# A change to a kernel

A Trainium2 kernel in raw Bass. Each change is traced through the code before it is run; then its result is given, and at the end why.

## The inputs

From the reference program:

~~~python
kernel_name = 'mk_gnn_preln_d4_gnn_r64_570b59'
~~~

The reference program's inputs, by name, type and shape:

~~~text
x: float32 [100000, 64]
src: int32 [25000]
dst: int32 [25000]
edge_attr_32: float32 [25000, 32]
L0_gnn_W_msg_w: float32 [64, 160]
L0_gnn_W_msg_b: float32 [64]
L0_gnn_W_w: float32 [128, 160]
L0_gnn_W_b: float32 [128]
L0_gnn_a: float32 [128, 1]
L1_gnn_fc_w: float32 [64, 64]
L1_gnn_fc_b: float32 [64]
L2_gnn_W1: float32 [64, 64]
L2_gnn_b1: float32 [64]
L2_gnn_W2: float32 [64, 64]
L2_gnn_b2: float32 [64]
L3_gnn_W1: float32 [64, 64]
L3_gnn_b1: float32 [64]
L3_gnn_W2: float32 [64, 64]
L3_gnn_b2: float32 [64]
~~~

## The kernel

This version passes the check below. Parts that the changes do not touch are left out, as marked.

~~~python
from contextlib import ExitStack
import concourse.bass as bass
from concourse import mybir
from concourse.alu_op_type import AluOpType as ALU
F32 = mybir.dt.float32
F16 = mybir.dt.float16
I32 = mybir.dt.int32
ACT = mybir.ActivationFunctionType
P = 128
N = 100000
E = 25000
F = 64
EF = 32
TILES = -(-E // P)
EPAD = TILES * P
GT = 4
GROUPS = TILES // GT
W = GT * P
# ... lines 19 to 21 left out
HALF = TILES // 2
# ... lines 23 to 28 left out
class Step:
    def __init__(self, h, off):
        self.h, self.off = h, off
    def at(self, c=0):
        return self.h * UNROLL + (self.off + c)
    def back(self, lag):
        return Step(self.h, self.off - lag)
    def ring(self, r):
        return self.off % r
    def turn(self, r):
        return self.h * (UNROLL // r) + self.off // r
def need(eng, sem, value, cap=None):
    if isinstance(value, int):
        if value <= 0:
            return
        if cap is not None:
            value = min(value, cap)
    eng.wait_ge(sem, value)
def pool_need(eng, s, sem, value):
# ... lines 48 to 50 left out
    eng.sem_inc(s["passed"], 1)
def pipeline(eng, n, parts):
    most = max(lag for lag, _ in parts)
    def slot(h, off, check):
        for lag, fn in parts:
            if not check or 0 <= off - lag < n:
                fn(Step(h, off - lag))
    head = -(-(most + UNROLL + 1) // UNROLL) * UNROLL
    tail = n // UNROLL * UNROLL
    for t in range(head):
        slot(0, t, True)
    with eng.Fori(head // UNROLL, tail // UNROLL) as h:
        for j in range(UNROLL):
            slot(h, j, False)
    for t in range(tail, n + most):
        slot(0, t, True)
def build(nc, A, out):
    with ExitStack() as top:
        def sb(name, shape, dt=F32, ctx=top):
            return ctx.enter_context(nc.sbuf_tensor(name, shape, dt))
        def dram(name, shape, dt=F32):
            return nc.dram_tensor(name, shape, dt).ap()
        bank = [top.enter_context(nc.psum_tensor(f"bank{i}", [P, 512], F32)) for i in range(8)]
        C = dict(
            ident=sb("ident", [P, P]), center=sb("center", [P, P]), mean=sb("mean", [P, P]),
# ... lines 76 to 78 left out
            take_sum=sb("take_sum", [P, F]),
            src=sb("src_i", [P, TILES], I32), dst=sb("dst_i", [P, TILES], I32),
            scat=sb("scat_i", [P, TILES], I32), slot=sb("slot_i", [P, TILES], I32),
            slotf=sb("slot_f", [P, TILES]), oscale=sb("oscale", [P, TILES]))
# ... lines 83 to 91 stand in the diff
            res=[dram(f"res{i}", (F, EPAD)) for i in range(3)],
            own=[dram(f"self{i}", (F, EPAD)) for i in range(4)],
            h3=dram("h3_cols", (F, EPAD)))
        K = dict(nc=nc, A=A, out=out, bank=bank, C=C, D=D, sb=sb)
        with ExitStack() as ctx:
            hist = index_phase(K, ctx)
            table_phase(K, ctx, hist)
# ... lines 99 to 103 left out
        for stage in "BCDEF":
            edge_phase(K, stage)
def sems(nc, ctx, prefix, names):
    def made(name, keys):
        return {k: one(f"{prefix}_{name}{k}", ctx, nc) for k in keys}
    out = {}
    for name, _, ring in (n.partition(":") for n in names.split()):
        if ring == "n":
            out[name] = made(name, (1, 2, 3))
        elif ring:
            out[name] = made(name, range(int(ring)))
        else:
            out[name] = one(f"{prefix}_{name}", ctx, nc)
    return out
def one(name, ctx, nc):
    sem = nc.alloc_semaphore(name)
    ctx.phase_sems.append(sem)
    return sem
class Phase:
    def __init__(self, nc):
        self.nc, self.buffers, self.phase_sems = nc, ExitStack(), []
    def enter_context(self, buffer):
        return self.buffers.enter_context(buffer)
# ... lines 127 to 133 left out
def index_phase(K, outer):
    nc, A, C, D, bank = K["nc"], K["A"], K["C"], K["D"], K["bank"]
# ... lines 136 to 140 left out
    with Phase(nc) as ctx:
        def sb(name, shape, dt=F32):
            return ctx.enter_context(nc.sbuf_tensor(name, shape, dt))
# ... lines 144 to 164 left out
        s = sems(nc, ctx, "ix", "cleared loaded weights pool v pe evac rows")
        mark = {}
        with nc.Block() as block:
            NW = 9 + 8 + 10
            @block.vector
            def _(v):
# ... lines 171 to 189 left out
                link(v.tensor_tensor(C["center"][:, :], C["center"][:, :], C["ident"][:, :], ALU.add))
# ... lines 191 to 196 left out
                v.wait_ge(s["loaded"], 9 * 16)
                link(v.tensor_copy(ef[:, :, :], ed[:, :, :]))
                same, last = q[:, 0, :], q[:, 1, :]
# ... lines 200 to 246 left out
            def _(g):
                g.memset(C["ident"][:, :], 0.0).then_inc(s["pool"], 1)
                g.wait_ge(s["pool"], 1)
                g.affine_select(out=C["ident"][:, :], in_=C["ident"][:, :], compare_op=ALU.not_equal, fill=1.0,
                                base=0, pattern=[[-1, P]], channel_multiplier=1).then_inc(s["pool"], 1)
                g.iota(io[:, :], pattern=[[1, LO]], base=0, channel_multiplier=0).then_inc(s["pool"], 1)
                g.iota(tn[:, :], pattern=[[P, TILES]], base=P, channel_multiplier=0).then_inc(s["pool"], 1)
                g.iota(pn[:, :], pattern=[[0, 1]], base=0, channel_multiplier=1).then_inc(s["pool"], 1)
            @block.sync
            def _(sp):
                def load(dst_ap, src_ap, sem=s["weights"]):
                    sp.dma_start(dst_ap, src_ap).then_inc(sem, 16)
                sp.wait_ge(s["cleared"], 1)
                full = (HALF - 1) * 256
# ... lines 261 to 278 left out
                for tile_, name in ((wm, "L0_gnn_W_msg_w"), (ww, "L0_gnn_W_w")):
                    load(tile_[:, 0:F], A[name][:, 0:F])
                    load(tile_[:, F:96], A[name][:, 2 * F:160])
                    load(tile_[:, 96:160], A[name][:, F:2 * F])
                load(wb[:, :], A["L0_gnn_W_b"].rearrange("(f o) -> f o", o=1))
                load(a_col[:, :], A["L0_gnn_a"])
                load(fcw[:, :], A["L1_gnn_fc_w"])
                load(C["fc"][F:F + 1, :], A["L1_gnn_fc_b"].rearrange("(o f) -> o f", o=1), s["rows"])
# ... lines 287 to 295 stand in the diff
                pe.matmul(bank[0][0:1, 0:HALF], q[:, 4, 255:256], C["ident"][0:HALF, 0:HALF], start=True, stop=True)
                pe.matmul(bank[0][0:1, 128:128 + HALF], q[:, 3, 255:256], C["ident"][0:HALF, 0:HALF],
                          start=True, stop=True).then_inc(s["pe"], 1)
# ... lines 299 to 301 left out
                for i, a in enumerate((ef[:, 0, :], ef[:, 1, :], q[:, 2, :], q[:, 1, :])):
                    for j in range(2):
                        last = pe.transpose(bank[2 + i][:, 128 * j:128 * j + HALF], a[:, 128 * j:128 * j + P],
                                            C["ident"][0:HALF, 0:HALF])
                last.then_inc(s["pe"], 1)
                pe.wait_ge(s["v"], mark["a"])
                pe.wait_ge(s["weights"], NW * 16)
# ... lines 309 to 321 left out
def table_phase(K, outer, H):
    nc, A, C, D, bank = K["nc"], K["A"], K["C"], K["D"], K["bank"]
    with Phase(nc) as ctx:
        def sb(name, shape, dt=F32):
            return ctx.enter_context(nc.sbuf_tensor(name, shape, dt))
# ... lines 327 to 336 left out
        ring = sb("x_ring", [P, 2, GT * F])
        idx_ring = sb("x_idx_ring", [P, 2, GT], I32)
        s = sems(nc, ctx, "tb", "hot counted v rooted stored indexed gathered:2 kept:2 passed")
        with nc.Block() as block:
# ... lines 341 to 375 left out
            def _(pe):
                def count(g):
                    k = g.ring(R)
                    first = isinstance(g.at(), int) and g.at() == 0
                    final = isinstance(g.at(), int) and g.at() == TILES - 1
                    pe.wait_ge(s["hot"], g.at(1))
                    for m in range(2):
# ... lines 383 to 387 left out
                        last = pe.matmul(bank[2 + m][0:HALF, :], d_h2[:, k, part], d_lo[:, k, :], start=False,
# ... lines 389 to 395 left out
            def _(sp):
                def keep(g):
# ... lines 398 to 412 left out
def unit_phase(K, kind):
    nc, A, C, D, bank = K["nc"], K["A"], K["C"], K["D"], K["bank"]
# ... lines 415 to 418 left out
    with Phase(nc) as ctx:
        def sb(name, r, shape=W, dt=F32):
            return ctx.enter_context(nc.sbuf_tensor(f"{kind}_{name}", [P, r, shape], dt))
        x_in, xT, h1, x2, h2, res = sb("x_in", 4), sb("xT", 2), sb("h1", 2), sb("x2", 4), sb("h2", 2), sb("res", 2)
        act2, x3, h3, act3, y, x4, rows = (sb("act2", 2), sb("x3", 4), sb("h3", 2), sb("act3", 2), sb("y", 1),
                                           sb("x4", 2), sb("rows", 2))
        square, std, rstd = (sb(a, 3) for a in ("square", "std", "rstd"))
# ... lines 426 to 452 left out
        with nc.Block() as block:
            @block.sync
            def _(sp):
                def load(g):
# ... lines 457 to 460 left out
                def keep(i):
# ... lines 462 to 482 left out
                parts = [(0, load)] + [keep(i) for i in range(len(kept))]
# ... lines 484 to 498 left out
            def _(pe):
                def turn(g):
                    pe.wait_ge(s["loaded"][g.ring(4)], g.turn(4) * 16 + 16)
                    need(pe, s["xT"], g.at(), n)
                    for j in range(GT):
                        last = pe.transpose(bank[0][:, j * P:j * P + P], x_in[:, g.ring(4), j * P:j * P + P],
                                            C["ident"][:, :])
                    last.then_inc(s["turned"], 1)
                def center(i, src, ready, r):
# ... lines 508 to 513 left out
                def variance(i):
# ... lines 515 to 538 left out
                def turn_back(g):
                    pe.wait_ge(s["x4"], g.at(1))
                    need(pe, s["out_rows"], g.at())
                    for j in range(GT):
                        last = pe.transpose(bank[7][:, j * P:j * P + P], x4[:, g.ring(2), j * P:j * P + P],
                                            C["ident"][:, :])
                    last.then_inc(s["outT"], 1)
                parts = [variance(1)]
# ... lines 547 to 556 left out
            def _(act_):
# ... lines 558 to 565 left out
                def squares(i):
# ... lines 567 to 578 left out
                def deviation(i):
# ... lines 580 to 585 left out
                def relu(i):
# ... lines 587 to 598 left out
                parts = [log_var(1)]
# ... lines 600 to 607 left out
            def _(v):
                reads = {1: bool(convs), 2: True, 3: node}
                def normalise(i):
                    def part(g):
# ... lines 612 to 618 left out
                        if i == 1 and convs:
# ... lines 620 to 622 left out
                            v.tensor_tensor(x2[:, g.ring(4), :], xT[:, g.ring(2), :], h1[:, g.ring(2), :],
                                            ALU.add).then_inc(s["x2"], 1)
                        if i == 2:
# ... lines 626 to 628 left out
                            v.tensor_tensor(res[:, g.ring(2), :], x2[:, g.ring(4), :], h2[:, g.ring(2), :],
                                            ALU.add).then_inc(s["res"], 1)
                    return NORM_LAG[i], part
                def layer2(g):
                    v.wait_ge(s["conv2"][2], g.at(1))
                    v.wait_ge(s["res"], g.at(1))
# ... lines 635 to 637 left out
                    v.scalar_tensor_tensor(x3[:, g.ring(4), :], bank[6][:, :], C["bias"][:, 1:2],
                                           res[:, g.ring(2), :], ALU.add, ALU.add).then_inc(s["x3"], 1)
                def layer3(g):
# ... lines 641 to 643 left out
                    v.scalar_tensor_tensor(y[:, 0, :], bank[6][:, :], C["bias"][:, 3:4], h3[:, g.ring(2), :],
                                           ALU.add, ALU.add).then_inc(s["y"], 1)
# ... lines 646 to 648 left out
                    v.scalar_tensor_tensor(x4[:, g.ring(2), :], y[:, 0, :], 0.0, x3[:, g.ring(4), :],
                                           ALU.max, ALU.add).then_inc(s["x4"], 1)
                parts = [normalise(1)]
# ... lines 652 to 656 left out
def gather(s, eng, table, rows, idx, ring, idx_ring, per, width, reader, count):
    def fetch(g):
        k = g.ring(2)
        pool_need(eng, s, reader[k], g.turn(2) * count)
        eng.tensor_copy(idx_ring[:, k, 0:per], idx[:, bass.ds(g.at() * per, per)]).then_inc(s["indexed"], 1)
        pool_need(eng, s, s["indexed"], g.at(1))
        for j in range(per):
            eng.indirect_dma_start(
                out=ring[:, k, j * width:(j + 1) * width], out_offset=None, in_=table,
                in_offset=bass.IndirectOffsetOnAxis(ap=idx_ring[:, k, j:j + 1], axis=0),
                bounds_check=rows - 1, oob_is_err=False).then_inc(s["gathered"][k], 16)
    pipeline(eng, TILES // per, [(0, fetch)])
    for k in range(2):
        eng.wait_ge(s["gathered"][k], (TILES // per - k + 1) // 2 * 16 * per)
def look_up(K, s, eng, ring, idx_ring):
    C = K["C"]
    def fetch(g):
        k = g.ring(2)
        pool_need(eng, s, s["copied"], g.at(-1) * 2)
        eng.tensor_copy(idx_ring[:, k, :], C["src"][:, bass.ds(g.at() * GT, GT)]) \
            .then_inc(s["indexed"], 1)
# ... lines 678 to 683 left out
    def copy(g):
# ... lines 685 to 687 left out
        eng.tensor_copy(C["slotf"][:, bass.ds(g.at() * GT, GT)], got[:, :, 0]).then_inc(s["copied"], 1)
        eng.tensor_copy(C["oscale"][:, bass.ds(g.at() * GT, GT)], got[:, :, 1]).then_inc(s["copied"], 1)
    pipeline(eng, GROUPS, [(0, fetch), (1, copy)])
def mask_phase(K):
    nc, C, D, bank = K["nc"], K["C"], K["D"], K["bank"]
    with Phase(nc) as ctx:
        loc = ctx.enter_context(nc.sbuf_tensor("loc", [P, 2, TILES], F32))
        turned = ctx.enter_context(nc.sbuf_tensor("mask_rows", [HALF, 3, 2, P], F32))
        s = sems(nc, ctx, "mk", "made turned copied stored")
        with nc.Block() as block:
            @block.vector
            def _(v):
# ... lines 700 to 702 left out
                v.tensor_tensor(loc[:, 1, :], loc[:, 0, :], C["oscale"][:, :], ALU.mult).then_inc(s["made"], 1)
                v.wait_ge(s["turned"], 1)
                for i in range(3):
                    last = v.tensor_copy(turned[:, i, :, :].rearrange("p j c -> p (j c)"), bank[i][0:HALF, 0:2 * P])
                last.then_inc(s["copied"], 1)
            @block.tensor
            def _(pe):
                pe.wait_ge(s["made"], 2)
                for i, a in enumerate((loc[:, 0, :], loc[:, 1, :], C["oscale"][:, :])):
                    for j in range(2):
                        last = pe.transpose(bank[i][0:HALF, j * P:j * P + P], a[:, j * HALF:(j + 1) * HALF],
                                            C["ident"][:, :])
                last.then_inc(s["turned"], 1)
# ... lines 716 to 722 stand in the diff
def pair_cols(pairs, g):
    return pairs[bass.ds(g.at() * (GT // 2), GT // 2), :, :].rearrange("q (h f) n -> f (q h) n", h=2)
def cols(a, g):
    return a[:, bass.ds(g.at() * W, W)]
def spread(row, g, partitions):
    return row[:, bass.ds(g.at() * W, W)].broadcast_to([partitions, W])
def attention_phase(K):
    nc, A, C, D, bank = K["nc"], K["A"], K["C"], K["D"], K["bank"]
    n = GROUPS
    with Phase(nc) as ctx:
        def sb(name, p, r, w=W):
            return ctx.enter_context(nc.sbuf_tensor(f"at_{name}", [p, r, w], F32))
        feat, xd, hd, same = sb("feat", P, 4), sb("xd", F, 4), sb("hd", F, 4), sb("same", P, 4)
        edge_in = sb("edge_in", P, 4, GT * 64)
        seam, z, logit, peak = sb("seam", P, 2), sb("z", P, 2), sb("logit", P, 2), sb("peak", P, 2, W + 1)
        da, db = sb("da", P, 2), sb("db", P, 2)
# ... lines 739 to 745 stand in the diff
                 "turned rows res_stored:2 rows_stored:2 pe_passed")
        with nc.Block() as block:
            @block.sync
            def _(sp):
                def load(g):
# ... lines 751 to 756 left out
                    def get(dst, src):
                        sp.dma_start(dst, src).then_inc(s["loaded"][k], 16)
# ... lines 759 to 768 left out
                    else:
                        get(e[:, :, 0:EF],
                            A["edge_attr_32"][bass.ds(g.at() * W, W), :].rearrange("(t p) f -> p t f", p=P))
                def load_x(g):
                    k = g.ring(4)
                    need(sp, s["x1"], g.at(-3), n)
                    sp.dma_start(xd[:, k, :].rearrange("p (t c) -> p t c", c=P), pair_cols(D["dst_pairs"][0], g)) \
                        .then_inc(s["loaded_x"][k], 16)
                def keep(g):
# ... lines 778 to 788 stand in the diff
            def loaded(g):
                return g.turn(4) * 64 + (80 if isinstance(g.at(), int) and g.at() == n - 1 else 64)
            @block.gpsimd
# ... lines 792 to 794 left out
            def _(pe):
                def turn_edges(g):
                    k = g.ring(4)
                    pe.wait_ge(s["loaded"][k], loaded(g))
                    need(pe, s["edge_copied"], g.at())
                    pe.sem_inc(s["pe_passed"], 1)
                    for t in range(GT):
                        last = pe.matmul(bank[0][64:P, t * P:t * P + P], edge_in[:, k, t * 64:t * 64 + 64],
                                         C["ident"][:, :], start=True, stop=True)
                    last.then_inc(s["edge_turned"], 1)
                def logits(g):
# ... lines 806 to 810 left out
                    pe.matmul(bank[1][:, :], C["v_d"][:, :], hd[:, k, :], start=False, stop=True).then_inc(s["logits"], 1)
                def mix(g):
                    k = g.ring(2)
                    pe.wait_ge(s["total"], g.at(1))
                    need(pe, s["agg"], g.at())
                    pe.sem_inc(s["pe_passed"], 1)
                    pe.matmul(bank[2][0:F, :], C["wm_se"][:, :], total[0:96, k, :], start=True, stop=True)
                    pe.matmul(bank[3][0:F, :], C["take_sum"][:, :], total[:, k, :], start=True, stop=True)
                    pe.matmul(bank[4][0:F, :], C["wm_d"][:, :], hd[:, g.ring(4), :], start=True, stop=True) \
                        .then_inc(s["mixed"], 1)
                def center(g):
# ... lines 822 to 828 stand in the diff
                    need(pe, s["std"], g.at())
                    pe.sem_inc(s["pe_passed"], 1)
                    pe.matmul(bank[6][0:F, :], C["mean"][0:F, 0:F], square[:, g.ring(2), :], start=True, stop=True) \
                        .then_inc(s["var"], 1)
                def turn(g):
                    pe.wait_ge(s["h1"], g.at(1))
                    need(pe, s["rows"], g.at())
                    pe.sem_inc(s["pe_passed"], 1)
                    for t in range(GT):
# ... lines 838 to 844 stand in the diff
                def copy_edges(g):
                    act.wait_ge(s["edge_turned"], g.at(1))
                    need(act, s["part"], g.at(-3), n)
                    need(act, s["logits"], g.at(-3), n)
                    act.activation(feat[F:P, g.ring(4), :], bank[0][F:P, :], ACT.Copy).then_inc(s["edge_copied"], 1)
                def bias_logits(g):
                    act.wait_ge(s["logits"], g.at(1))
# ... lines 852 to 854 left out
                def weights(g):
# ... lines 856 to 862 left out
                def invert_sum(g):
# ... lines 864 to 868 left out
                    act.activation(inv[:, k, :], lnsum[:, k, :], ACT.Exp, scale=-1.0).then_inc(s["inv"], 1)
                def relu_agg(g):
# ... lines 871 to 873 left out
                    act.activation(relu[:, k, :], agg[:, k, :], ACT.Relu, bias=C["bias"][0:F, 4:5]).then_inc(s["relu"], 1)
                def squares(g):
                    act.wait_ge(s["centered"], g.at(1))
                    need(act, s["var"], g.at(-1), n)
                    act.activation(square[:, g.ring(2), :], bank[5][0:F, :], ACT.Square).then_inc(s["squared"], 1)
                def deviation(g):
                    k = g.ring(2)
                    act.wait_ge(s["var"], g.at(1))
                    act.activation(std[:, k, :], bank[6][0:F, :], ACT.Ln, bias=C["eps"][0:F, 0:1]).then_inc(s["std"], 1)
                    act.wait_ge(s["std"], g.at(1))
                    need(act, s["h1"], g.at(-1), n)
                    act.activation(rstd[:, k, :], std[:, k, :], ACT.Exp, scale=-0.5).then_inc(s["rstd"], 1)
                def copy_rows(g):
# ... lines 887 to 894 stand in the diff
                    k = g.ring(2)
                    v.wait_ge(s["relu"], g.at(1))
# ... lines 897 to 903 stand in the diff
                    need(v, s["total"], g.at(-1), n)
                    v.tensor_tensor(part[:, k, :], feat[:, g.ring(4), :], weight[:, k, :], ALU.mult) \
                        .then_inc(s["part"], 1)
# ... lines 907 to 909 left out
                    need(v, s["total"], g.at())
                    first = isinstance(g.at(), int) and g.at() == 0
                    v.tensor_tensor_scan(total[:, k, :], decay[:, k, :], part[:, k, :],
                                         0.0 if first else total[:, 1 - k, W - 1:W], ALU.mult, ALU.add) \
                        .then_inc(s["total"], 1)
                def maxima(g):
                    k = g.ring(2)
                    first = isinstance(g.at(), int) and g.at() == 0
# ... lines 918 to 927 left out
                    else:
                        v.tensor_copy(peak[:, k, 0:1], peak[:, 1 - k, W:W + 1]).then_inc(s["peak_in"], 1)
# ... lines 930 to 938 left out
                    v.tensor_tensor(da[:, k, :], seam[:, k, :], peak[:, k, 0:W], ALU.add).then_inc(s["da"], 1)
                    v.wait_ge(s["da"], g.at(1))
                    v.tensor_tensor(da[:, k, :], da[:, k, :], peak[:, k, 1:W + 1], ALU.subtract).then_inc(s["dd"], 1)
                def divide(g):
# ... lines 943 to 945 left out
                    v.tensor_tensor(scaled[:, k, :], bank[2][0:F, :], inv[:, k, :], ALU.mult).then_inc(s["scaled"], 1)
                    v.wait_ge(s["scaled"], g.at(1))
                    need(v, s["relu"], g.at(-1), n)
                    v.tensor_tensor(agg[:, k, :], bank[4][0:F, :], scaled[:, k, :], ALU.add).then_inc(s["agg"], 1)
                def normalise(g):
                    k = g.ring(2)
                    v.wait_ge(s["rstd"], g.at(1))
                    need(v, s["turned"], g.at(-1), n)
                    need(v, s["res"], g.at(-1), n)
                    v.scalar_tensor_tensor(h1[:, k, :], bank[5][0:F, :], 0.0, rstd[:, k, :], ALU.max, ALU.mult) \
# ... lines 956 to 968 stand in the diff
    i = "BCDEF".index(stage)
    first, mid, norm, last = stage == "B", stage in "CE", stage in "BD", stage == "F"
    KR = F + 1 if first else F
    weight = C["fc"][:, :] if first else C["wconv"][0:F, i - 1, 0:F]
    bias = None if first else C["bias"][0:F, i - 1:i]
    with Phase(nc) as ctx:
        def sb(name, p, r, w=W, dt=F32):
# ... lines 976 to 993 stand in the diff
        kept = [] if last else [(hs, s["hs"], D["own"][i])]
        if first:
            kept.append((res, s["res"], D["res"][1]))
        if stage == "D":
            kept.append((h, s["h"], D["h3"]))
        def kept_free(eng, g):
            if kept:
                need(eng, s["kept"][g.ring(2)], g.turn(2) * (16 * len(kept)))
        with nc.Block() as block:
            @block.sync
            def _(sp):
                def load(g):
                    k = g.ring(4)
# ... lines 1007 to 1025 stand in the diff
                    if norm:
                        get(base[:, k, :], cols(D["res"][0 if first else 1], g))
# ... lines 1028 to 1033 stand in the diff
                        sp.wait_ge(made, g.at(1))
                        sp.dma_start(cols(at, g), buf[:, k, :]).then_inc(s["kept"][k], 16)
                def keep_x(g):
                    k = g.ring(4)
                    sp.wait_ge(s["x"], g.at(1))
                    sp.dma_start(cols(D["res"][2], g), x[:, k, :]).then_inc(s["kept_x"][k], 16)
                def keep_rows(g):
                    k = g.ring(2)
# ... lines 1042 to 1049 stand in the diff
                if not last:
                    for k in range(2):
                        sp.wait_ge(s["kept"][k], (n - k + 1) // 2 * 16 * len(kept))
                        sp.wait_ge(s["rows_stored"][k], (n - k + 1) // 2 * 16)
            def loaded(g):
                return g.turn(4) * (16 * NL) + 16 * NL
            @block.gpsimd
            def _(gp):
                def fetch(g):
                    k = g.ring(2)
                    pool_need(gp, s, s["gs"] if first else s["turned"], g.at(-1))
                    gp.tensor_copy(idx_ring[:, k, :], C["slot"][:, bass.ds(g.at() * GT, GT)]).then_inc(s["indexed"], 1)
                    pool_need(gp, s, s["indexed"], g.at(1))
                    for j in range(GT):
                        gp.indirect_dma_start(
                            out=ring[:, k, j * F:(j + 1) * F], out_offset=None, in_=D["rows"][i],
                            in_offset=bass.IndirectOffsetOnAxis(ap=idx_ring[:, k, j:j + 1], axis=0),
                            bounds_check=EPAD, oob_is_err=False).then_inc(s["gathered"][k], 16)
                def send(g):
                    k = g.ring(2)
                    pool_need(gp, s, s["sent"][k], g.turn(2) * (16 * GT))
                    gp.tensor_copy(sent_idx[:, k, :], C["scat"][:, bass.ds(g.at() * GT, GT)]).then_inc(s["sent_indexed"], 1)
                    pool_need(gp, s, s["sent_indexed"], g.at(1))
                    pool_need(gp, s, s["rows"], g.at(1))
                    for j in range(GT):
                        gp.indirect_dma_start(
# ... lines 1076 to 1082 stand in the diff
            @block.tensor
            def _(pe):
                def turn(g):
                    k = g.ring(2)
                    if first:
                        pe.wait_ge(s["gs"], g.at(1))
                    else:
                        pe.wait_ge(s["gathered"][k], g.turn(2) * (16 * GT) + 16 * GT)
                    need(pe, s["part"], g.at(-1), n)
                    pe.sem_inc(s["pe_passed"], 1)
                    for t in range(GT):
                        fin = pe.transpose(bank[k][0:F, t * P:t * P + P], src_turned[:, k, t * F:t * F + F],
                                           C["ident"][:, :])
                    fin.then_inc(s["turned"], 1)
                def product(g):
                    k = g.ring(2)
                    pe.wait_ge(s["total"] if first else s["full"], g.at(1))
                    need(pe, s["scaled"], g.at(-1), n)
                    pe.sem_inc(s["pe_passed"], 1)
                    pe.matmul(bank[2 + k][0:F, :], weight, (total if first else full)[:, k, :],
# ... lines 1103 to 1111 stand in the diff
                    need(pe, s["std"], g.at())
                    pe.sem_inc(s["pe_passed"], 1)
                    pe.matmul(bank[5][0:F, :], C["mean"][0:F, 0:F], square[:, g.ring(2), :], start=True, stop=True) \
# ... lines 1115 to 1128 stand in the diff
                def relu(g):
                    k = g.ring(2)
                    act.wait_ge(s["scaled"], g.at(1))
                    need(act, s["hs"], g.at(-1), n)
                    act.activation(h[:, k, :], scaled[:, k, :], ACT.Relu, bias=bias).then_inc(s["h"], 1)
# ... lines 1134 to 1140 stand in the diff
                    act.activation(std[:, k, :], bank[5][0:F, :], ACT.Ln, bias=C["eps"][0:F, 0:1]).then_inc(s["std"], 1)
                    act.wait_ge(s["std"], g.at(1))
                    need(act, s["h"], g.at(-1), n)
                    act.activation(rstd[:, k, :], std[:, k, :], ACT.Exp, scale=-0.5).then_inc(s["rstd"], 1)
                def copy_rows(g):
                    k = g.ring(2)
                    act.wait_ge(s["turned_back"], g.at(1))
                    if last:
# ... lines 1149 to 1157 stand in the diff
                    k = g.ring(2)
                    v.wait_ge(s["product"], g.at(1))
                    need(v, s["h"] if mid else (s["y"] if last else s["x"]), g.at(-1), n)
                    v.tensor_tensor(scaled[:, k, :], bank[2 + k][0:F, :], factor[:, g.ring(4), :], ALU.mult) \
                        .then_inc(s["scaled"], 1)
                    if mid:
                        return
                    v.wait_ge(s["scaled"], g.at(1))
                    need(v, s["turned_back"] if last else s["centered"], g.at(-1), n)
                    if norm and first:
                        need(v, s["res"], g.at(-1), n)
                    if stage == "D":
                        need(v, s["kept_x"][g.ring(4)], g.turn(4) * 16)
                    if first:
                        v.tensor_tensor(x[:, g.ring(4), :], scaled[:, k, :], base[:, g.ring(4), :], ALU.add).then_inc(s["x"], 1)
                    elif norm:
# ... lines 1174 to 1179 stand in the diff
                        v.wait_ge(s["y"], g.at(1))
                        v.scalar_tensor_tensor(x[:, g.ring(4), :], y[:, k, :], 0.0, base[:, g.ring(4), :],
                                               ALU.max, ALU.add).then_inc(s["x"], 1)
                def sum_runs(g):
                    k = g.ring(2)
                    start = isinstance(g.at(), int) and g.at() == 0
                    v.wait_ge(s["turned"], g.at(1))
# ... lines 1187 to 1193 left out
                    v.tensor_tensor_scan(total[:, k, :], same[:, g.ring(4), :], part[:, g.ring(4), :],
                                         0.0 if start else total[:, 1 - k, W - 1:W], ALU.mult, ALU.add) \
                        .then_inc(s["total"], 1)
                    if not first:
                        v.wait_ge(s["total"], g.at(1))
                        need(v, s["product"], g.at(-1), n)
                        v.tensor_tensor(full[:, k, :], total[:, k, :], before[:, g.ring(4), :], ALU.add) \
                            .then_inc(s["full"], 1)
                def normalise(g):
                    k = g.ring(2)
                    v.wait_ge(s["rstd"], g.at(1))
# ... lines 1205 to 1211 stand in the diff
                        kept_free(v, g)
                        v.tensor_tensor(res[:, k, :], x[:, g.ring(4), :], h[:, k, :], ALU.add).then_inc(s["res"], 1)
                def scale(g):
                    k = g.ring(2)
# ... lines 1216 to 1222 stand in the diff
                    v.wait_ge(s["loaded"][g.ring(4)], loaded(g))
                    need(v, s["part"], g.at(-1), n)
                    v.tensor_tensor(given[:, k, :], own[:, g.ring(4), :], local[:, g.ring(4), :], ALU.mult) \
                        .then_inc(s["given"], 1)
                    if first:
                        v.wait_ge(s["gathered"][k], g.turn(2) * (16 * GT) + 16 * GT)
                        need(v, s["turned"], g.at(-1), n)
                        v.tensor_tensor(
                            gs[:, k, :].rearrange("p (t f) -> p t f", f=F),
# ... lines 1232 to 1240 stand in the diff
def kernel(**inputs):
    import numpy as _np
    import concourse.bacc as _bacc
    from concourse import mybir as _mybir
# ... lines 1245 to 1256 left out
~~~

## The check

Each version is built for the chip and then run in the instruction-level simulator with its race detector on. The run must end, and the outputs must be finite and agree with the reference within bounds. A version can fail by a data race, a semaphore race, a deadlock, NaN or inf, wrong values, a read of memory that it has not written, or a refusal by the build. The simulator fills memory that was never written with NaN and refuses most reads of bytes that still belong to an earlier tile.

## Change 1, to the kernel above

~~~diff
--- before.py
+++ after.py
@@ -83,9 +83,9 @@
         D = dict(
             xs=dram("xs_rows", (EPAD, F)), xd=dram("xd_rows", (EPAD, F)),
             table=dram("node_table", (HI * LO, 2)),
-            same=dram("same_row", (1, EPAD)), f1=dram("f1_row", (1, EPAD)), f2=dram("f2_row", (1, EPAD)),
-            local=dram("local_row", (1, EPAD)), localo=dram("localo_row", (1, EPAD)),
+            same=dram("same_row", (1, EPAD)), f2=dram("f2_row", (1, EPAD)),
             osc=dram("osc_row", (1, EPAD)),
+            row_sets=[dram(f"row_set{i}", (1, 3, EPAD)) for i in range(2)],
             src_pairs=[dram(f"src_pairs{i}", (TILES // 2, P, P)) for i in range(5)],
             dst_pairs=[dram(f"dst_pairs{i}", (TILES // 2, P, P)) for i in range(2)],
             rows=[dram(f"slot_rows{i}", (EPAD + 1, F)) for i in range(5)],
@@ -287,9 +287,11 @@
                 for i in range(5):
                     load(D["rows"][i][ZERO_ROW:ZERO_ROW + 1, :], zrow[:, :], s["rows"])
                 sp.wait_ge(s["v"], mark["f"])
-                for row, i in ((D["same"], 0), (D["f1"], 5), (D["f2"], 6)):
+                sets = D["row_sets"]
+                for row, i in ((D["same"], 0), (D["f2"], 6), (sets[0][:, 1, :], 0), (sets[0][:, 2, :], 5),
+                               (sets[1][:, 1, :], 0), (sets[1][:, 2, :], 6)):
                     load(row.rearrange("o (p c) -> (o p) c", c=256), q[:, i, :], s["rows"])
-                sp.wait_ge(s["rows"], 9 * 16)
+                sp.wait_ge(s["rows"], 12 * 16)
             @block.tensor
             def _(pe):
                 pe.wait_ge(s["v"], mark["scan"])
@@ -716,7 +718,7 @@
             @block.sync
             def _(sp):
                 sp.wait_ge(s["copied"], 1)
-                for i, row in enumerate((D["local"], D["localo"], D["osc"])):
+                for i, row in enumerate((D["row_sets"][1][:, 0, :], D["row_sets"][0][:, 0, :], D["osc"])):
                     sp.dma_start(row.rearrange("o (j t c) -> (o t) j c", j=2, t=HALF), turned[:, i, :, :]) \
                         .then_inc(s["stored"], 16)
                 sp.wait_ge(s["stored"], 48)
@@ -739,7 +741,8 @@
         decay, weight = sb("decay", P, 2), sb("weight", P, 2)
         part, total = sb("part", P, 2), sb("total", P, 2)
         lnsum, inv, scaled, agg, relu = (sb(a, F, 2) for a in ("lnsum", "inv", "scaled", "agg", "relu"))
-        x1, square, std, rstd, h1, res = (sb(a, F, 2) for a in ("x1", "square", "std", "rstd", "h1", "res"))
+        x1, square, std, rstd, h1, res = (sb(a, F, 4 if a == "x1" else 2) for a in
+                                            ("x1", "square", "std", "rstd", "h1", "res"))
         rows = sb("rows", P, 2, GT * F)
         s = sems(nc, ctx, "at", "filled loaded:4 loaded_x:4 edge_turned edge_copied seam logits z logit peak peak_in da db dd decay "
                  "weight part total mixed lnsum inv scaled agg relu x1 centered squared var std rstd h1 res "
@@ -778,11 +781,13 @@
                     k = g.ring(2)
                     sp.wait_ge(s["res"], g.at(1))
                     sp.dma_start(cols(D["res"][0], g), res[:, k, :]).then_inc(s["res_stored"][k], 16)
+                def keep_rows(g):
+                    k = g.ring(2)
                     sp.wait_ge(s["rows"], g.at(1))
                     sp.dma_start(tile_rows(D["rows"][0], g), rows[:, k, :].rearrange("p (t f) -> p t f", f=F)) \
                         .then_inc(s["rows_stored"][k], 16)
                 sp.wait_ge(s["filled"], 1)
-                pipeline(sp, n, [(6, keep), (0, load), (2, load_x)])
+                pipeline(sp, n, [(8, keep_rows), (7, keep), (0, load), (2, load_x)])
                 for k in range(2):
                     sp.wait_ge(s["res_stored"][k], (n - k + 1) // 2 * 16)
                     sp.wait_ge(s["rows_stored"][k], (n - k + 1) // 2 * 16)
@@ -822,7 +827,7 @@
                     pe.wait_ge(s["x1"], g.at(1))
                     need(pe, s["h1"], g.at())
                     pe.sem_inc(s["pe_passed"], 1)
-                    pe.matmul(bank[5][0:F, :], C["center"][0:F, 0:F], x1[:, g.ring(2), :], start=True, stop=True) \
+                    pe.matmul(bank[5][0:F, :], C["center"][0:F, 0:F], x1[:, g.ring(4), :], start=True, stop=True) \
                         .then_inc(s["centered"], 1)
                 def variance(g):
                     pe.wait_ge(s["squared"], g.at(1))
@@ -838,7 +843,7 @@
                         last = pe.transpose(bank[7][:, t * F:t * F + F], h1[:, g.ring(2), t * P:t * P + P],
                                             C["ident"][0:F, 0:F])
                     last.then_inc(s["turned"], 1)
-                pipeline(pe, n, [(1, logits), (3, mix), (4, center), (0, turn_edges), (5, turn), (4, variance)])
+                pipeline(pe, n, [(3, mix), (5, variance), (1, logits), (6, turn), (0, turn_edges), (4, center)])
             @block.scalar
             def _(act):
                 act.preload_act_table_set("natural_log_exp_and_others")
@@ -887,8 +892,8 @@
                     act.wait_ge(s["turned"], g.at(1))
                     need(act, s["rows_stored"][g.ring(2)], g.turn(2) * 16)
                     act.activation(rows[:, g.ring(2), :], bank[7][:, 0:GT * F], ACT.Copy).then_inc(s["rows"], 1)
-                pipeline(act, n, [(1, bias_logits), (3, invert_sum), (4, squares), (0, copy_edges), (1, weights),
-                                  (3, relu_agg), (4, deviation), (5, copy_rows)])
+                pipeline(act, n, [(3, invert_sum), (5, deviation), (1, bias_logits), (3, relu_agg), (6, copy_rows),
+                                  (0, copy_edges), (4, squares), (1, weights)])
             @block.vector
             def _(v):
                 def residual(g):
@@ -897,7 +902,7 @@
                     v.wait_ge(s["loaded_x"][g.ring(4)], g.turn(4) * 16 + 16)
                     need(v, s["centered"], g.at(-1), n)
                     need(v, s["res"], g.at(-1), n)
-                    v.tensor_tensor(x1[:, k, :], xd[:, g.ring(4), :], relu[:, k, :], ALU.add).then_inc(s["x1"], 1)
+                    v.tensor_tensor(x1[:, g.ring(4), :], xd[:, g.ring(4), :], relu[:, k, :], ALU.add).then_inc(s["x1"], 1)
                 def sum_runs(g):
                     k = g.ring(2)
                     v.wait_ge(s["weight"], g.at(1))
@@ -956,13 +961,13 @@
                         .then_inc(s["h1"], 1)
                     v.wait_ge(s["h1"], g.at(1))
                     need(v, s["res_stored"][k], g.turn(2) * 16)
-                    v.tensor_tensor(res[:, k, :], x1[:, k, :], h1[:, k, :], ALU.add).then_inc(s["res"], 1)
+                    v.tensor_tensor(res[:, k, :], x1[:, g.ring(4), :], h1[:, k, :], ALU.add).then_inc(s["res"], 1)
                 def seams(g):
                     k = g.ring(2)
                     v.wait_ge(s["loaded"][g.ring(4)], loaded(g))
                     need(v, s["dd"], g.at(-1), n)
                     v.tensor_scalar(seam[:, k, :], same[:, g.ring(4), :], FAR, -FAR, ALU.mult, ALU.add).then_inc(s["seam"], 1)
-                pipeline(v, n, [(4, residual), (2, sum_runs), (1, maxima), (3, divide), (4, normalise), (0, seams)])
+                pipeline(v, n, [(4, residual), (2, sum_runs), (3, divide), (5, normalise), (1, maxima), (0, seams)])
 def edge_phase(K, stage):
     nc, A, C, D, bank = K["nc"], K["A"], K["C"], K["D"], K["bank"]
     n = GROUPS
@@ -976,18 +981,20 @@
             return ctx.enter_context(nc.sbuf_tensor(f"{stage}_{name}", [p, r, w], dt))
         ring, idx_ring = sb("ring", P, 2, GT * F), sb("idx_ring", P, 2, GT, I32)
         sent_idx = sb("sent_idx", P, 2, GT, I32)
-        own, local = sb("own", F, 4), sb("local", F, 4)
-        same, factor, nfactor, before, base, h3in = (sb(a, KR if a == "same" else F, 4) for a in
-                                                     ("same", "factor", "nfactor", "before", "base", "h3in"))
+        own, nfactor, before, base, h3in = (sb(a, F, 4) for a in ("own", "nfactor", "before", "base", "h3in"))
+        sets = ctx.enter_context(nc.sbuf_tensor(f"{stage}_sets", [KR, 4, 3, W], F32))
+        local, same, factor = sets[0:F, :, 0, :], sets[:, :, 1, :], sets[0:F, :, 2, :]
         given, part = sb("given", F, 2), sb("part", KR, 4)
         total, full, scaled, x, y = sb("total", KR, 2), sb("full", F, 2), sb("scaled", F, 2), sb("x", F, 4), sb("y", F, 2)
         square, std, rstd, h, hs, res = (sb(a, F, 2) for a in ("square", "std", "rstd", "h", "hs", "res"))
+        SCALE = 4 if norm else 3
+        TURN_BACK = SCALE + 1 if not last else 3
         gs = sb("gs", P, 2, GT * F)
         rows = sb("rows", P, 2, GT * F)
-        s = sems(nc, ctx, stage, "indexed gathered:2 passed loaded:4 gs turned given part total full product scaled y x "
+        s = sems(nc, ctx, stage, "indexed gathered:2 passed loaded:4 loaded_late:4 gs turned given part total full product scaled y x "
                  "centered squared var std rstd h hs res turned_back rows kept:2 kept_x:4 rows_stored:2 sent:2 sent_indexed "
                  "pe_passed")
-        NL = 4 + (not first) + (2 if first else 0) + (norm) + (2 if last else 0)
+        NL = 2 + 1 + norm + 2 * last
         src_turned = gs if first else ring
         hs_buf = x if last else hs
         made_last = s["x"] if last else s["hs"]
@@ -1007,19 +1014,15 @@
                     need(sp, s["given"], g.at(-3), n)
                     need(sp, s["total"], g.at(-3), n)
                     need(sp, s["scaled"], g.at(-3), n)
-                    need(sp, s["x"], g.at(-3), n) if not mid else need(sp, s["hs"], g.at(-3), n)
-                    if not last:
-                        need(sp, s["hs"], g.at(-3), n)
+                    need(sp, s["hs"] if mid else s["x"], g.at(-3), n)
                     if not first:
                         need(sp, s["full"], g.at(-3), n)
                     def get(dst, src):
                         sp.dma_start(dst, src).then_inc(s["loaded"][k], 16)
                     get(own[:, k, :].rearrange("p (t c) -> p t c", c=P), pair_cols(D["src_pairs"][i], g))
-                    get(local[:, k, :], spread(D["localo"] if first else D["local"], g, F))
-                    get(same[:, k, :], spread(D["same"], g, KR))
-                    get(factor[:, k, :], spread(D["f1"] if first else D["f2"], g, F))
+                    get(sets[:, k, :, :], D["row_sets"][0 if first else 1][:, :, bass.ds(g.at() * W, W)]
+                        .broadcast_to([KR, 3, W]))
                     if first:
-                        get(nfactor[:, k, :], spread(D["f2"], g, F))
                         get(part[F:F + 1, k, :], D["osc"][:, bass.ds(g.at() * W, W)])
                     else:
                         get(before[:, k, :], cols(D["own"][i - 1], g))
@@ -1028,6 +1031,10 @@
                     if last:
                         get(base[:, k, :], cols(D["res"][2], g))
                         get(h3in[:, k, :], cols(D["h3"], g))
+                def load_late(g):
+                    k = g.ring(4)
+                    need(sp, s["hs"], g.at(-3), n)
+                    sp.dma_start(nfactor[:, k, :], spread(D["f2"], g, F)).then_inc(s["loaded_late"][k], 16)
                 def keep(g):
                     k = g.ring(2)
                     for buf, made, at in kept:
@@ -1042,8 +1049,9 @@
                     sp.wait_ge(s["rows"], g.at(1))
                     sp.dma_start(tile_rows(D["rows"][i + 1], g), rows[:, k, :].rearrange("p (t f) -> p t f", f=F)) \
                         .then_inc(s["rows_stored"][k], 16)
-                parts = [] if last else [(6, keep_rows), (5, keep)]
-                pipeline(sp, n, ([(4, keep_x)] if stage == "D" else []) + parts + [(0, load)])
+                parts = [] if last else [(TURN_BACK + 2, keep_rows), (SCALE + 2, keep)]
+                pipeline(sp, n, ([(4, keep_x)] if stage == "D" else []) + parts + [(0, load)]
+                         + ([(2, load_late)] if norm else []))
                 if stage == "D":
                     for k in range(4):
                         sp.wait_ge(s["kept_x"][k], (n - k + 3) // 4 * 16)
@@ -1076,7 +1084,7 @@
                             out=K["out"], out_offset=bass.IndirectOffsetOnAxis(ap=sent_idx[:, k, j:j + 1], axis=0),
                             in_=rows[:, k, j * F:(j + 1) * F], in_offset=None,
                             bounds_check=N - 1, oob_is_err=False).then_inc(s["sent"][k], 16)
-                pipeline(gp, n, [(0, fetch)] + ([(5, send)] if last else []))
+                pipeline(gp, n, [(0, fetch)] + ([(TURN_BACK + 1, send)] if last else []))
                 if last:
                     for k in range(2):
                         gp.wait_ge(s["sent"][k], (n - k + 1) // 2 * 16 * GT)
@@ -1103,9 +1111,9 @@
                               start=True, stop=True).then_inc(s["product"], 1)
                 def center(g):
                     pe.wait_ge(s["x"], g.at(1))
-                    need(pe, s["h"], g.at())
+                    need(pe, s["h"], g.at(-1), n)
                     pe.sem_inc(s["pe_passed"], 1)
-                    pe.matmul(bank[4][0:F, :], C["center"][0:F, 0:F], x[:, g.ring(4), :], start=True, stop=True) \
+                    pe.matmul(bank[4 + 3 * g.ring(2)][0:F, :], C["center"][0:F, 0:F], x[:, g.ring(4), :], start=True, stop=True) \
                         .then_inc(s["centered"], 1)
                 def variance(g):
                     pe.wait_ge(s["squared"], g.at(1))
@@ -1115,14 +1123,14 @@
                         .then_inc(s["var"], 1)
                 def turn_back(g):
                     pe.wait_ge(made_last, g.at(1))
-                    need(pe, s["rows"], g.at(-1), n)
+                    need(pe, s["rows"], g.at())
                     pe.sem_inc(s["pe_passed"], 1)
                     for t in range(GT):
-                        fin = pe.transpose(bank[6 + g.ring(2)][:, t * F:t * F + F],
+                        fin = pe.transpose(bank[6][:, t * F:t * F + F],
                                            hs_buf[:, g.ring(4 if last else 2), t * P:t * P + P], C["ident"][0:F, 0:F])
                     fin.then_inc(s["turned_back"], 1)
-                parts = [(2, product)] + ([(3, center)] if norm else []) + [(4, turn_back)]
-                pipeline(pe, n, parts + ([(3, variance)] if norm else []) + [(0, turn)])
+                parts = [(1, turn), (2, product)] + ([(4, variance)] if norm else []) + [(TURN_BACK, turn_back)]
+                pipeline(pe, n, parts + ([(3, center)] if norm else []))
             @block.scalar
             def _(act):
                 act.preload_act_table_set("natural_log_exp_and_others")
@@ -1134,7 +1142,7 @@
                 def squares(g):
                     act.wait_ge(s["centered"], g.at(1))
                     need(act, s["var"], g.at(-1), n)
-                    act.activation(square[:, g.ring(2), :], bank[4][0:F, :], ACT.Square).then_inc(s["squared"], 1)
+                    act.activation(square[:, g.ring(2), :], bank[4 + 3 * g.ring(2)][0:F, :], ACT.Square).then_inc(s["squared"], 1)
                 def deviation(g):
                     k = g.ring(2)
                     act.wait_ge(s["var"], g.at(1))
@@ -1149,9 +1157,9 @@
                         need(act, s["sent"][k], g.turn(2) * (16 * GT))
                     else:
                         need(act, s["rows_stored"][k], g.turn(2) * 16)
-                    act.activation(rows[:, k, :], bank[6 + k][:, 0:GT * F], ACT.Copy).then_inc(s["rows"], 1)
-                parts = ([(2, relu)] if mid else []) + ([(3, squares)] if norm else []) + [(4, copy_rows)]
-                pipeline(act, n, parts + ([(3, deviation)] if norm else []))
+                    act.activation(rows[:, k, :], bank[6][:, 0:GT * F], ACT.Copy).then_inc(s["rows"], 1)
+                parts = ([(2, relu)] if mid else []) + ([(4, deviation)] if norm else [])
+                pipeline(act, n, parts + [(TURN_BACK, copy_rows)] + ([(3, squares)] if norm else []))
             @block.vector
             def _(v):
                 def finish(g):
@@ -1174,6 +1182,7 @@
                         v.scalar_tensor_tensor(x[:, g.ring(4), :], scaled[:, k, :], bias, base[:, g.ring(4), :],
                                                ALU.add, ALU.add).then_inc(s["x"], 1)
                     else:
+                        need(v, s["turned_back"], g.at(-3), n)
                         need(v, s["x"], g.at(-1), n)
                         v.scalar_tensor_tensor(y[:, k, :], scaled[:, k, :], bias, h3in[:, g.ring(4), :],
                                                ALU.add, ALU.add).then_inc(s["y"], 1)
@@ -1205,7 +1214,7 @@
                     need(v, s["hs"], g.at(-1), n)
                     if stage == "D":
                         kept_free(v, g)
-                    v.scalar_tensor_tensor(h[:, k, :], bank[4][0:F, :], 0.0, rstd[:, k, :], ALU.max, ALU.mult) \
+                    v.scalar_tensor_tensor(h[:, k, :], bank[4 + 3 * k][0:F, :], 0.0, rstd[:, k, :], ALU.max, ALU.mult) \
                         .then_inc(s["h"], 1)
                     if first:
                         v.wait_ge(s["h"], g.at(1))
@@ -1216,7 +1225,9 @@
                     v.wait_ge(s["h"], g.at(1))
                     kept_free(v, g)
                     need(v, s["turned_back"], g.at(-1), n)
-                    v.tensor_tensor(hs[:, k, :], h[:, k, :], (nfactor if first else factor)[:, g.ring(4), :],
+                    if norm:
+                        v.wait_ge(s["loaded_late"][g.ring(4)], g.turn(4) * 16 + 16)
+                    v.tensor_tensor(hs[:, k, :], h[:, k, :], (nfactor if norm else factor)[:, g.ring(4), :],
                                     ALU.mult).then_inc(s["hs"], 1)
                 def give(g):
                     k = g.ring(2)
@@ -1232,9 +1243,8 @@
                             ring[:, k, :].rearrange("p (t f) -> p t f", f=F),
                             C["oscale"][:, bass.ds(g.at() * GT, GT)].rearrange("p (t o) -> p t o", o=1)
                             .broadcast_to([P, GT, F]), ALU.mult).then_inc(s["gs"], 1)
-                parts = [(2, finish), (1, sum_runs)] + ([(3, normalise)] if norm else [])
-                parts += ([] if last else [(3, scale)]) + [(0, give)]
-                pipeline(v, n, parts)
+                parts = [(2, finish), (1, sum_runs)] + ([(4, normalise)] if norm else [])
+                pipeline(v, n, parts + ([] if last else [(SCALE, scale)]) + [(0, give)])
 _INS = ["x", "src", "dst", "edge_attr_32", "L0_gnn_W_msg_w", "L0_gnn_W_msg_b", "L0_gnn_W_w", "L0_gnn_W_b",
         "L0_gnn_a", "L1_gnn_fc_w", "L1_gnn_fc_b", "L2_gnn_W1", "L2_gnn_b1", "L2_gnn_W2", "L2_gnn_b2",
         "L3_gnn_W1", "L3_gnn_b1", "L3_gnn_W2", "L3_gnn_b2"]
~~~

### Trace

1. Hunks in order.
 - DRAM: `same`, `f2` and `osc` stay. `f1`, `local` and `localo` go. `row_sets` adds two (1, 3, EPAD) tensors.
 - Index phase: six row stores, with `rows` awaited at 12*16.
 - Mask phase: plane 0 of each set is written, plus `osc`.
 - Attention: `x1` becomes ring 4, the row store is split from `keep` (lags 8 and 7), and all engine lists are reordered. `normalise`/`variance`/`deviation` move to lag 5 and `turn`/`copy_rows` to lag 6.
 - Edge buffers: one `sets` tensor [KR,4,3,W], `SCALE`, `TURN_BACK`, semaphores `loaded_late:4`, and a new `NL`.
 - Edge sync: one get for three rows, fewer waits, `load_late` at lag 2, and new store lags.
 - Edge gpsimd: `send` moves to `TURN_BACK + 1`.
 - Edge PE: `center` alternates banks 4 and 7, `turn_back` uses bank 6 only, and the order is new.
 - Edge ScalarE: `squares` follows the bank, `copy_rows` reads bank 6, and `deviation` is at 4.
 - Edge VectorE: `finish` gains a wait for `last`, `normalise` and `scale` move to lag 4 when `norm`, and `nfactor` is used for `norm`.

2. Rows. TILES = 196 and EPAD = 25088 = 98*256, so each store of `q[:, i, :]` covers a row. The `rows` semaphore counts 1 (`C["fc"]` bias) + 5 (zero rows) + 6 = 12, which matches `12 * 16`. Set 0 holds localo, same, f1 and set 1 holds local, same, f2. These are the sources the old gets chose for `first` and otherwise. Planes 1 and 2 are waited for at the end of the index phase, and plane 0 under `sp.wait_ge(s["stored"], 48)`. All three planes are written before the edge stages.

3. `NL`. Stage B gets own, sets, osc and base: 4 = 2+1+1. C and E get own, sets and before: 3. D adds base: 4. F adds base and h3in: 5 = 2+1+2. The printed gets agree with the constant.

4. Attention: does any engine wait on something later in its own stream? VectorE in slot t runs `residual(t-4)`, `sum_runs(t-2)`, `divide(t-3)`, `normalise(t-5)`, `maxima(t-1)`, `seams(t)`. `residual` has `need(v, s["res"], g.at(-1), n)`, which with g = t-4 is res >= t-5. Earlier slots ran `normalise` through group t-6, which is t-5 increments. For t = 6, g = 2 and the need is 1; `normalise(0)` ran in slot 5. Closed.

5. Attention across engines.
 - PE `center(t-4)` needs h1 >= t-4, so `normalise(t-5)` in slot t. That waits for rstd of t-5, which comes from `deviation(t-5)` and `variance(t-5)`, both ahead of `center` and `squares` in their lists.
 - `variance(t-5)` needs `squares(t-5)` from slot t-1. `turn(t-6)` needs h1 from slot t-1 and rows >= t-6 from `copy_rows(t-7)`.
 - `residual(t-4)` needs centered >= t-5, from slot t-1.

 No cycle shows in the printed waits.

6. `x1` slot reuse: group g+4 overwrites the slot of g. The wait res >= (g+4)-1 = g+3 covers the last reader of group g, and the centered wait covers PE. Bank 5 is rewritten by `center(g)` only after h1 >= g, so `normalise(g-1)` has read it. That in turn follows rstd, hence `squares(g-1)`. Closed.

7. Edge stage B (`first`, `norm`), so `SCALE = 4` and `TURN_BACK = 5`. The VectorE list is `[(2, finish), (1, sum_runs)] + [(4, normalise)]`, then `(4, scale)` and `(0, give)`. `slot` calls the parts in list order. Slot t therefore issues `finish(t-2)`, `sum_runs(t-1)`, `normalise(t-4)`, `scale(t-4)`, `give(t)`.

8. Can `finish` still pass its wait on `res`? The unchanged lines are `if norm and first:` with `need(v, s["res"], g.at(-1), n)`. `at(c)` gives off + c, so group g asks for res >= g-1. In this stage `res` is raised only at the end of `normalise`: `v.tensor_tensor(res[:, k, :], x[...], h[...], ALU.add).then_inc(s["res"], 1)`, on the same VectorE stream.

9. First trips:
 - Slot 2: `finish(0)` has value -1, so `need` returns.
 - Slot 3: `finish(1)` has value 0 and returns. No `normalise` runs, since 3-4 < 0.
 - Slot 4: `finish(2)` waits for res >= 1. `normalise(0)` belongs to slot 4 too, but after `finish` and `sum_runs`. The count is 0.

 Slot 4 is in the statically emitted head, because head exceeds the greatest lag. A middle trip t = 100 asks for 97 while `normalise` has run only through group 95, which is 96 increments. The wait is one ahead everywhere.

10. Was the count satisfied before? With `normalise` at lag 3, slot 3 issued `normalise(0)` ahead of `finish(2)` in slot 4, so res reached 1. The old relation was exactly tight and one extra slot of lag breaks it. The cap n only lowers values above 196 and does not help. The Trainium skill (the PSUM page's queue notes) describes this engine's queue as strict FIFO, so `normalise(0)` cannot overtake the wait.

11. Could any other engine raise `res`? SyncE only waits on it in `keep`, then raises `kept`. No printed PE, ScalarE or gpsimd line increments it. VectorE stops in slot 4 of stage B and the rest of the pipeline drains into waits on it.

12. Remaining places. `center(t-3)` needs h >= t-4, so `normalise(t-5)`, from slot t-1; closed. With alternating banks, `center(g)` reuses the bank of g-2, and h >= g-1 covers it. Bank 7 was freed by removing the second `turn_back` bank, and banks 2 and 3 stay with `product`. `turn_back` on bank 6 waits rows >= g, so the copy of g-1 is done. `nfactor` is guarded by hs >= g-3. In stage D the `res` wait is absent (`first` is false), and its centered wait is met from slot t-1. In F the added turned_back >= g-3 protects `x`, whose reader is `turn_back` at lag 3; with g = t-2 it needs `turn_back(t-6)`, already issued. These hold.

13. Weighing. Everything before stage B traces clean in the printed lines. The fault in stage B is a self-wait on one in-order engine, certain on every schedule, met at group 2. Nothing printed races earlier. The forecast is a deadlock in stage B, with VectorE waiting for `res` >= 1.

Verdict before the run: it deadlocks (chance of passing: 3 in 100).

### Result

The version deadlocked.

~~~text
DeadlockException: Deadlock detected!
simulate(): machine quiescent with 9 timeline(s) still parked — deadlock:
  Core 0: DVE waits for an instruction of its own.
  The program has branches, so an instruction said to be still to come may never run.
  Core 0: DVE is stuck at I-10823 (TensorTensor, kernel.py:1180): B_res (Sem129) is 0 and must be >= 1. DVE I-10834 (TensorTensor, kernel.py:1222) would add 1, but comes 6 instructions after this wait, on the same engine; 16 more instructions would add to it.
  Core 0: ACT is stuck at I-10562 (Activation, kernel.py:1149): B_var (Sem124) is 1 and must be >= 2. PE I-10150 (Matmult, kernel.py:1122) would add 1, but comes 8 instructions after I-10138, where PE is stuck; 15 more instructions would add to it.
  Core 0: SP is stuck at I-9497 (DMACopy, kernel.py:1042): B_hs (Sem128) is 0 and must be >= 1. DVE I-10837 (TensorTensor, kernel.py:1230) would add 1, but comes 8 instructions after I-10823, where DVE is stuck; 16 more instructions would add to it.
  Core 0: PE is stuck at I-10138 (EventSemaphore, just before kernel.py:1102): B_gs (Sem112) is 4 and must be >= 5. DVE I-10843 (TensorTensor, kernel.py:1241) would add 1, but comes 12 instructions after I-10823, where DVE is stuck; 12 more instructions would add to it.
  Core 0: PL is stuck at I-9928 (EventSemaphore, just before kernel.py:1069): B_gs
~~~

## Trying a fix

Steps 8 to 10 found it: the stuck TensorTensor at 1180 is `finish(2)`, wanting `B_res` 1, and 1222 is the later `normalise(0)`. The ring of four `x` slots needs only res >= g-3; the tighter wait also covered two-slot `h`, so that wait moves to `normalise`.

~~~diff
--- before.py
+++ after.py
@@ -1174,5 +1174,5 @@
                     need(v, s["turned_back"] if last else s["centered"], g.at(-1), n)
                     if norm and first:
-                        need(v, s["res"], g.at(-1), n)
+                        need(v, s["res"], g.at(-3), n)
                     if stage == "D":
                         need(v, s["kept_x"][g.ring(4)], g.turn(4) * 16)
@@ -1213,4 +1213,6 @@
                     v.wait_ge(s["rstd"], g.at(1))
                     need(v, s["hs"], g.at(-1), n)
+                    if first:
+                        need(v, s["res"], g.at(-1), n)
                     if stage == "D":
                         kept_free(v, g)
~~~

In slot t `finish(t-2)` asks for res >= t-5, while slot t-1 has issued t-4 increments; `normalise(t-4)` asks for t-5 as well. Neither waits on later work, and the slots of `x` and `h` stay guarded through the tail. Space and DMA counts are unchanged. The deadlock stopped the run in stage B, so a second fault in stages B to F may still be hidden. Chance of passing: 82 in 100.

The patched version passed the check.

The run confirms that `finish` needs no later `res` and that no second fault stops the run; the patched version was not run on a chip. The patch cures the fault and keeps the new lags. The wait added in `normalise` is not proven necessary: through slot 50, `finish` asks for the same count first, and in slots 51 and 52 hs >= g-1 comes from `scale(g-2)`, queued behind that `res`.

## Why change 1 failed

The rule comes from the code and the message: an in-order engine cannot wait for its own later increment. The Trainium skill gives VectorE a strict FIFO queue, so a chip would hang too (not run). Before the change, `normalise` at lag 3 protected the wait: the increment asked for in slot t had been issued in slot t-1.

The trace in hindsight. The forecast was right. Steps 8 and 9 decided it, with the right semaphore, slot and group.

Step 5 is false in "`residual(t-4)` needs centered >= t-5, from slot t-1": that count is reached by `center(t-6)`, at lag 4 in slot t-2. Step 9 is false in "A middle trip t = 100": n = GROUPS = 196 // 4 = 49, so with a largest lag of 4 VectorE's last slot is 52. At t = 30 the wait asks for 27 and 26 are made. Step 10 is false in "values above 196": the cap n is 49. Step 1 is false in "all engine lists are reordered": in the attention phase SyncE keeps the order of `keep`, `load` and `load_x`, and the diff does not touch GpSimd there. Step 12 overstates the wait added in F: the unchanged wait above it in `finish` already asks for turned_back >= g-1, so the added one guards nothing new.

The first result settles the self-wait; reaching stage B's wait also shows that the attention phase did not deadlock. The clean verdicts on stages C to F are supported only by the patched version's pass.

To carry over. When a stage's lag grows in a software pipeline, recompute each wait on its semaphore on the same engine: the count asked for must be reached by what is issued before the wait, in previous slots, in parts listed earlier in the same slot or earlier in the same part. If it is not, compare the wait with the ring of each buffer that it guards. Here the ring of 4 needs only `g.at(-3)`; a buffer with a smaller ring keeps the tighter count before its own write, unless other ordering already covers it.
